# A change to a kernel

A Trainium2 kernel in Tile. Each change is traced through the code before it is run; then its result is given, and at the end why.

## The inputs

The reference program's inputs, by name, type and shape:

~~~text
x: float32 [16, 1024, 256]
adj: int32 [1024, 1024]
L0_gnn_mlp1_w: float32 [256, 512]
L0_gnn_mlp1_b: float32 [512]
L0_gnn_mlp2_w: float32 [512, 256]
L0_gnn_mlp2_b: float32 [256]
L0_gnn_W_fc: float32 [512, 512]
L0_gnn_a_fc: float32 [1024, 1]
L0_gnn_W_hand: float32 [256, 256]
L0_gnn_a_hand: float32 [512, 1]
L1_gnn_W: float32 [256, 256]
L1_gnn_a: float32 [512, 1]
~~~

## The kernel

This version passes the check below. Parts that the changes do not touch are left out, as marked.

~~~python
from contextlib import ExitStack
import concourse.bass as bass
import concourse.tile as tile
from concourse import mybir
from concourse._compat import with_exitstack
from concourse.masks import make_identity
F32 = mybir.dt.float32
BF16 = mybir.dt.bfloat16
I32 = mybir.dt.int32
U8 = mybir.dt.uint8
AF = mybir.ActivationFunctionType
OP = mybir.AluOpType
AX = mybir.AxisListType
PSUM = bass.MemoryType.PSUM
P = 128
HALF = 512
BIG = 1.0e30
EPS = 1e-5
SLOPE_A = 0.2
# ... lines 20 to 25 left out
def fast_path(ctx: ExitStack, tc: tile.TileContext, alarm, x, adj, w1, b1, w2, b2, w_fc, a_fc,
              w_hand, a_hand, w_l1, a_l1, out):
    nc = tc.nc
    NB, N, F = x.shape
    H = w1.shape[1]
    NT = N // P
    FC = F // P
    HC = H // P
    NH = N // HALF
    TH = HALF // P
    R = H + 2
    K = H + 1
    const = ctx.enter_context(tc.tile_pool(name="const", bufs=1))
    big = ctx.enter_context(tc.tile_pool(name="big", bufs=1))
    work = ctx.enter_context(tc.tile_pool(name="work", bufs=2))
    small = ctx.enter_context(tc.tile_pool(name="small", bufs=3))
    psum = ctx.enter_context(tc.tile_pool(name="psum", bufs=1, space=PSUM))
    dram = ctx.enter_context(tc.tile_pool(name="dram", bufs=1, space=bass.MemoryType.DRAM))
    def mm_psum(name):
        return psum.tile([P, HALF], F32, tag="mm", name=name, bufs=4)
    def tr_psum(name):
        return psum.tile([P, HALF], F32, tag="tr", name=name, bufs=2)
    def bc_psum(name):
        return psum.tile([P, NH * HALF], F32, tag="bc", name=name, bufs=1)
# ... lines 50 to 64 left out
    nc.gpsimd.affine_select(out=upto, in_=upto, pattern=[[1, P]], compare_op=OP.is_ge, fill=0.0,
                            base=0, channel_multiplier=-1)
    after = const.tile([P, P], F32, name="after")
# ... lines 68 to 76 left out
    def attention_weight(src, vec, kc, fo, parts, name):
        per = fo // parts
        extra = 2 // parts
        lo = 0 if parts == 2 else extra
# ... lines 81 to 89 left out
    def weight_columns(t, a_bc, kc, fo, parts):
        per = fo // parts
        lo = 0 if parts == 2 else 2
# ... lines 93 to 106 left out
    wfc_sb, wfc_columns = attention_weight(w_fc, a_fc, HC, H, 2, "wfc_sb")
    adj_sb = []
    for lo, n, tag, bufs in ((0, 4, "resT", 2), (4, 2, "onat", 1), (6, 2, "x", 3)):
        if tag == "x":
            x_second = load_x(1, "xn")
        a_t = big.tile([P, n, N], I32, tag=tag, name=f"adj_{lo}", bufs=bufs)
# ... lines 113 to 116 left out
    wh_sb, wh_columns = attention_weight(w_hand, a_hand, FC, F, 1, "wh_sb")
    wl_sb, wl_columns = attention_weight(w_l1, a_l1, FC, F, 1, "wl_sb")
# ... lines 119 to 121 left out
    def less_columns():
# ... lines 123 to 128 left out
    sorted_d = [nc.dram_tensor(f"sorted{k}", [N, R], F32, kind="Internal").ap() for k in range(2)]
    fine_d = [dram.tile([N + 1, 2 * K], F32, name=f"fine{k}") for k in range(2)]
    coarse_d = [dram.tile([P + 1, 2 * K], F32, name=f"coarse{k}") for k in range(2)]
    zero = work.tile([1, K], F32, tag="carry", name="zero", bufs=2)
# ... lines 133 to 141 left out
    def build_masks(t):
        a_t = adj_sb[t]
        valid = work.tile([P, N], BF16, tag="part", name=f"valid_{t}")
        count = small.tile([P, 1], F32, tag="count", name=f"count_{t}")
        nc.vector.tensor_scalar(valid, a_t, 0.0, None, op0=OP.is_gt, op1=OP.add, accum_out=count)
        junk = work.tile([P, N], U8, tag="junk", name=f"low_{t}", bufs=1)
        nc.scalar.activation(junk, a_t, AF.Relu, scale=-1.0, accum_out=wrong[:, 0, t:t + 1])
# ... lines 149 to 156 left out
    PAIR = 2 * P
    NQ = N // PAIR
    ATT = 8
    def at(lo, hi, steps):
        for i, step in enumerate(steps):
            table.append((lo + (hi - lo) * i / len(steps), len(table), step))
# ... lines 163 to 166 left out
    def cols(t2d, first=0, n=None):
        n = t2d.shape[1] if n is None else n
        return [t2d[:, first + u:first + u + 1] for u in range(n)]
    def row_broadcast(dst, col):
        for u in range(len(col)):
            nc.tensor.transpose(dst[:, u * P:(u + 1) * P], col[u].to_broadcast([P, P]), ident)
    class Norm:
# ... lines 174 to 193 left out
        def turn(self, t):
            h, u = divmod(t, TH)
            if self.hT is None:
                self.hT = big.tile([P, FC, N], F32, tag="hT", name=f"hT{self.name}", bufs=2)
# ... lines 198 to 206 left out
        def stats_steps(self, h):
            return [partial(self.stats, t) for t in tiles(h)] + [partial(self.root, h)]
        def turn_at(self, t0, h, ahead=2.5):
            at(t0 - ahead, t0 - ahead + 1.6, [partial(self.center, t) for t in tiles(h)])
            at(t0, t0 + 0.1, [partial(self.turn, t) for t in tiles(h)])
# ... lines 212 to 215 left out
    class Masked:
# ... lines 217 to 222 left out
        def project(self, t):
# ... lines 224 to 229 left out
            hT = self.get_hT()
# ... lines 231 to 234 left out
        def extremes(self):
            f2 = self.hm[:, :, 1]
            self.ext = small.tile([P, 2], F32, tag="ext", name=f"ext{self.name}")
            nc.vector.tensor_reduce(self.ext[:, 0:1], f2, AX.X, OP.max)
            nc.vector.tensor_reduce(self.ext[:, 1:2], f2, AX.X, OP.min)
        def vectors(self):
            slope = self.slope
            f1, f2 = self.hm[:, :, 0], self.hm[:, :, 1]
            ext_ps = tr_psum(f"extps{self.name}")
            row_broadcast(ext_ps[:, :2 * P], cols(self.ext))
            top = small.tile([P, 4], F32, tag="top", name=f"top{self.name}")
            nc.vector.tensor_reduce(top[:, 0:1], ext_ps[:, :P], AX.X, OP.max)
            nc.vector.tensor_reduce(top[:, 1:2], ext_ps[:, P:2 * P], AX.X, OP.min)
            g = small.tile([P, NT], F32, tag="g", name=f"g{self.name}")
            nc.vector.tensor_scalar(g, f1, top[:, 0:1], 0.0, op0=OP.add, op1=OP.max)
            nc.vector.tensor_scalar(top[:, 2:3], top[:, 0:1], slope - 1.0, None, op0=OP.mult)
            nc.vector.tensor_scalar(top[:, 3:4], top[:, 0:1], -slope, None, op0=OP.mult)
            nc.vector.scalar_tensor_tensor(trouble[:, 1:2], top[:, 0:1], top[:, 1:2],
                                           trouble[:, 1:2], op0=OP.subtract, op1=OP.max)
            self.qwd = qwd = small.tile([P, 3, NT], F32, tag="qwd", name=f"qwd{self.name}")
            nc.scalar.activation(qwd[:, 0, :], g, AF.Exp, scale=slope - 1.0)
            nc.scalar.activation(qwd[:, 1, :], f2, AF.Exp, bias=top[:, 2:3], scale=1.0 - slope)
            nc.scalar.activation(qwd[:, 2, :], f2, AF.Exp, bias=top[:, 3:4], scale=slope)
            nc.vector.tensor_scalar_max(qwd[:, 1, :], qwd[:, 1, :], W_MIN)
            nc.vector.tensor_scalar_max(qwd[:, 2, :], qwd[:, 2, :], D_MIN)
        def row(self):
            rows_ps = bc_psum(f"rowsps{self.name}")
            row_broadcast(rows_ps, cols(self.qwd[:, 0, :]))
            self.rows = work.tile([P, N], F32, tag="rows", name=f"rows{self.name}")
            nc.scalar.copy(self.rows, rows_ps)
        def scale(self, j):
            h = self.hm[:, j, 2:2 + F + self.ONES]
            nc.scalar.activation(h, h, AF.Copy, scale=self.qwd[:, 2, j:j + 1])
        def weight(self, q, j):
            a_t = big.tile([P, PAIR], F32, tag="att", name=f"att{self.name}_{q}_{j}", bufs=ATT)
            nc.vector.scalar_tensor_tensor(a_t, self.rows[:, q * PAIR:(q + 1) * PAIR],
                                           self.qwd[:, 1, j:j + 1],
                                           edge[:, j, q * PAIR:(q + 1) * PAIR], op0=OP.max,
                                           op1=OP.mult)
            self.att[q, j] = a_t
        def product(self, q, j):
            for t in (2 * q, 2 * q + 1):
                if j == 0:
                    self.out[t] = mm_psum(f"o{self.name}_{t}")
                nc.tensor.matmul(self.out[t][:, :F + self.ONES],
                                 lhsT=self.att[q, j][:, (t % 2) * P:(t % 2 + 1) * P],
                                 rhs=self.hm[:, j, 2:2 + F + self.ONES], start=(j == 0),
                                 stop=(j == NT - 1))
    class Gnn0(Masked):
        ONES = 2
        def finish(self, t):
            ps, name = self.out[t], f"{self.name}_{t}"
            rec = small.tile([P, 2], F32, tag="rec2", name=f"rec{name}")
            nc.vector.reciprocal(rec, ps[:, F:F + 2])
            e = work.tile([P, F], F32, tag="e2", name=f"e{name}", bufs=3)
            pos = work.tile([P, F], F32, tag="e1", name=f"pos{name}")
            nc.scalar.activation(e, ps[:, :F], AF.Relu, scale=rec[:, 1:2])
            nc.scalar.activation(pos, ps[:, :F], AF.Relu, scale=rec[:, 0:1])
            self.out[t] = e, pos
        def combine(self, t, o_nat):
            e, pos = self.out[t]
            nc.scalar.activation(e, e, AF.Exp, scale=-1.0)
            nc.scalar.activation(e, e, AF.Exp, bias=neg1)
# ... lines 298 to 300 left out
        def update(self, t, xt):
            nc.vector.scalar_tensor_tensor(xt[:, t, :], self.out[t], 0.0, xt[:, t, :], op0=OP.max,
                                           op1=OP.add)
    class Gnn1(Masked):
        def finish(self, t):
            ps = self.out[t]
            rec = small.tile([P, 1], F32, tag="rec1", name=f"rec{self.name}_{t}")
            nc.vector.reciprocal(rec, ps[:, F:F + 1])
            r = work.tile([P, F], F32, tag="e1", name=f"r{self.name}_{t}")
            nc.scalar.activation(r, ps[:, :F], AF.Relu, scale=rec)
# ... lines 311 to 313 left out
        def store(self, h, xt, b):
            nc.sync.dma_start(out[b, h * HALF:(h + 1) * HALF, :].rearrange("(t p) f -> p t f", p=P),
                              xt[:, h * TH:(h + 1) * TH, :])
    class Dense:
        def __init__(self, b):
            self.b = b
            self.resT = self.h_nat = self.oT = self.o_nat = None
            self.hps = {}
            self.writers, self.readers = [], []
            self.parts = {}
            self.got = {}
            self.dens = {}
        def mlp1(self, h, c, hT):
            if self.resT is None:
                self.resT = big.tile([P, HC, N], F32, tag="resT", name=f"resT_{self.b}", bufs=2)
            ps = mm_psum(f"m1_{self.b}_{h}_{c}")
            for kc in range(FC):
                nc.tensor.matmul(ps, lhsT=w1_sb[:, kc, c * P:(c + 1) * P],
                                 rhs=hT[:, kc, h * HALF:(h + 1) * HALF],
                                 start=(kc == 0), stop=(kc == FC - 1))
            nc.scalar.activation(self.resT[:, c, h * HALF:(h + 1) * HALF], ps, AF.Relu,
                                 bias=b1_sb[:, c:c + 1])
        def project(self, t, g):
            if self.h_nat is None:
                self.h_nat = big.tile([P, NT, 2, F + 1], F32, tag="seq", name=f"hnat_{self.b}",
                                      bufs=2)
                self.fs = small.tile([P, 2, NT], F32, tag="fs", name=f"fs_{self.b}")
            ps = mm_psum(f"h_{self.b}_{t}_{g}")
            for kc in range(HC):
                nc.tensor.matmul(ps[:, :F + 1], lhsT=self.resT[:, kc, t * P:(t + 1) * P],
                                 rhs=wfc_sb[:, kc, g, :], start=(kc == 0), stop=(kc == HC - 1))
            nc.scalar.copy(self.h_nat[:, t, g, :], ps[:, :F + 1])
            if g == 0:
                nc.gpsimd.tensor_copy(self.fs[:, 0, t:t + 1], self.h_nat[:, t, 0, F:])
                nc.gpsimd.memset(self.h_nat[:, t, 0, F:], 1.0)
        def columns(self):
            nc.vector.tensor_copy(self.fs[:, 1, :], self.h_nat[:, :, 1, F])
            self.ext = small.tile([P, 1], F32, tag="extd", name=f"extd_{self.b}")
            nc.vector.tensor_reduce(self.ext, self.fs[:, 1, :], AX.X, OP.max)
        def row(self):
            b, ext = self.b, self.ext
            r2_ps = bc_psum(f"r2ps_{b}")
            row_broadcast(r2_ps, cols(self.fs[:, 1, :]))
            self.r2 = work.tile([P, N], F32, tag="rows", name=f"r2_{b}")
            nc.scalar.copy(self.r2, r2_ps)
            ext_ps = tr_psum(f"extdps_{b}")
            row_broadcast(ext_ps[:, :P], [ext])
            self.top = small.tile([P, 3], F32, tag="topd", name=f"topd_{b}")
            nc.vector.tensor_reduce(self.top[:, 0:1], ext_ps[:, :P], AX.X, OP.max)
            nc.vector.tensor_scalar(self.top[:, 1:2], self.top[:, 0:1], -1.0, None, op0=OP.mult)
            nc.vector.tensor_scalar(self.top[:, 2:3], self.top[:, 0:1], -SLOPE_A, None,
                                    op0=OP.mult)
# ... lines 366 to 368 left out
        def rank(self, t):
            r2, rank = self.r2, self.ranks
            s = self.fs[:, 1, t:t + 1]
            junk = work.tile([P, N], U8, tag="junk", name=f"junk_{self.b}_{t}", bufs=1)
            if t:
                nc.vector.tensor_scalar(junk[:, :t * P], r2[:, :t * P], s, None, op0=OP.is_le,
                                        op1=OP.add, accum_out=rank[:, 0, t:t + 1])
            nc.vector.tensor_scalar(junk[:, t * P:], r2[:, t * P:], s, None, op0=OP.is_lt,
                                    op1=OP.add, accum_out=rank[:, 1, t:t + 1])
            nc.vector.scalar_tensor_tensor(junk[:, t * P:(t + 1) * P], r2[:, t * P:(t + 1) * P], s,
                                           after, op0=OP.is_equal, op1=OP.mult,
                                           accum_out=rank[:, 2, t:t + 1])
            nc.vector.scalar_tensor_tensor(self.place[:, t:t + 1], rank[:, 0, t:t + 1],
                                           rank[:, 1, t:t + 1], rank[:, 2, t:t + 1], op0=OP.add,
                                           op1=OP.add)
        def scatter(self, t):
            made = nc.gpsimd.indirect_dma_start(
                out=sorted_d[self.b % 2],
                out_offset=bass.IndirectOffsetOnAxis(ap=self.place[:, t:t + 1], axis=0),
                in_=self.h_nat[:, t].rearrange("p g f -> p (g f)"), in_offset=None)
            if self.b >= 2:
                for reader in dense[self.b - 2].readers:
                    wait_for(made, reader, "the buffer is read")
            for other in self.writers:
                tc.declare_no_dep(made.ins, other.ins, query=mybir.DependencyQuery.ANY_SYNC,
                                  reason="distinct rows")
            self.writers.append(made)
        def query(self):
            f1 = self.fs[:, 0, :]
            self.q = small.tile([P, NT], F32, tag="qd", name=f"qd_{self.b}")
            nc.vector.tensor_scalar(self.q, f1, self.top[:, 0:1], 0.0, op0=OP.add, op1=OP.max)
            nc.scalar.activation(self.q, self.q, AF.Exp, scale=SLOPE_A - 1.0)
            self.signs = small.tile([P, NT], F32, tag="signs", name=f"signs_{self.b}")
        def sign(self, t):
            junk = work.tile([P, N], mybir.dt.int8, tag="junk2", name=f"junk2_{self.b}_{t}",
                             bufs=1)
            nc.scalar.activation(junk, self.r2, AF.Sign, bias=self.fs[:, 0, t:t + 1],
                                 accum_out=self.signs[:, t:t + 1])
        def count(self):
            self.k = k = small.tile([P, 2, NT], I32, tag="k", name=f"k_{self.b}")
            nc.vector.tensor_scalar(k[:, 0, :], self.signs, -0.5, N / 2, op0=OP.mult, op1=OP.add)
            nc.vector.tensor_scalar(k[:, 1, :], k[:, 0, :], 3, None, op0=OP.arith_shift_right)
        def read_sorted(self):
            self.xs = big.tile([P, NT, R], F32, tag="seq", name=f"xs_{self.b}", bufs=2)
            rows = sorted_d[self.b % 2].rearrange("(p r) f -> p r f", p=P)
            for h in range(2):
                reader = nc.sync.dma_start(self.xs[:, half(h)], rows[:, half(h)])
                for made in self.writers:
                    wait_for(reader, made, "rows of the buffer")
                self.readers.append(reader)
        def sums_begin(self):
            b = self.b
            self.bd = small.tile([P, 2, NT], F32, tag="bd", name=f"bd_{b}")
            self.tt = big.tile([P, NT, K], F32, tag="seq", name=f"tt_{b}", bufs=2)
            self.all_t = work.tile([P, K], F32, tag="part", name=f"all_{b}")
            nc.gpsimd.memset(self.tt[:, 0, :], 0.0)
        def sums_weights(self, h):
            f2 = self.xs[:, half(h), K]
            nc.scalar.activation(self.bd[:, 1, half(h)], f2, AF.Exp, bias=self.top[:, 2:3],
                                 scale=SLOPE_A)
            nc.scalar.activation(self.bd[:, 0, half(h)], f2, AF.Exp, bias=self.top[:, 1:2],
                                 scale=1.0)
        def sum_before(self, r):
            xs, bd, tt = self.xs, self.bd, self.tt
            if r == 0:
                nc.vector.tensor_scalar(tt[:, 1, :], xs[:, 0, :K], bd[:, 1, 0:1], None, op0=OP.mult)
            else:
                nc.vector.scalar_tensor_tensor(tt[:, r + 1, :] if r + 1 < NT else self.all_t,
                                               xs[:, r, :K], bd[:, 1, r:r + 1], tt[:, r, :],
                                               op0=OP.mult, op1=OP.add)
        def write_before(self):
            nc.sync.dma_start(fine_d[self.b % 2][:N, :K].rearrange("(p r) f -> p r f", p=P),
                              self.tt)
        def sum_behind(self, r):
            xs, bd = self.xs, self.bd
            if r == NT - 1:
                nc.vector.tensor_scalar(xs[:, r, :K], xs[:, r, :K], bd[:, 0, r:r + 1], None,
                                        op0=OP.mult)
            else:
                nc.vector.scalar_tensor_tensor(xs[:, r, :K], xs[:, r, :K], bd[:, 0, r:r + 1],
                                               xs[:, r + 1, :K], op0=OP.mult, op1=OP.add)
        def write_behind(self):
            nc.sync.dma_start(fine_d[self.b % 2][:N, K:].rearrange("(p r) f -> p r f", p=P),
                              self.xs[:, :, :K])
        def carry(self, s):
            lhsT, total = ((upto, self.all_t), (after, self.xs[:, 0, :]))[s]
            carry = work.tile([P, K], F32, tag="carry", name=f"carry_{self.b}_{s}", bufs=2)
            for lo, n in ((0, F + 1), (F + 1, F)):
                ps = mm_psum(f"carry_{self.b}_{s}_{lo}")
                nc.tensor.matmul(ps[:, :n], lhsT=lhsT, rhs=total[:, lo:lo + n], start=True,
                                 stop=True)
                nc.scalar.copy(carry[:, lo:lo + n], ps[:, :n])
            coarse = coarse_d[self.b % 2]
            nc.sync.dma_start(coarse[:P, K:] if s else coarse[1:P + 1, :K], carry)
        def gather(self, h, coarse, u):
            if h not in self.got:
                self.got[h] = big.tile([P, TH, 2 * K], F32, tag="seq", name=f"got_{self.b}_{h}",
                                       bufs=2)
            t = h * TH + u
            nc.gpsimd.indirect_dma_start(
                out=self.got[h][:, u, :], out_offset=None,
                in_=(coarse_d if coarse else fine_d)[self.b % 2][:, :],
                in_offset=bass.IndirectOffsetOnAxis(ap=self.k[:, coarse, t:t + 1], axis=0),
                **({"compute_op": OP.add} if coarse else {}))
        def share(self, h):
            got = self.got[h]
            qh = self.q[:, h * TH:(h + 1) * TH]
            den = self.dens[h] = small.tile([P, 2, TH], F32, tag="den", name=f"den_{self.b}_{h}")
            nc.vector.tensor_mul(den[:, 0, :], got[:, :, F], qh)
            nc.vector.tensor_add(den[:, 0, :], den[:, 0, :], got[:, :, K + F])
            nc.vector.reciprocal(den[:, 0, :], den[:, 0, :])
            nc.vector.tensor_mul(den[:, 1, :], den[:, 0, :], qh)
        def mean(self, h, u):
            got, den, name = self.got[h], self.dens[h], f"{self.b}_{h}_{u}"
            part = work.tile([P, K], F32, tag="part", name=f"part_{name}")
            nc.scalar.activation(part, got[:, u, :K], AF.Copy, scale=den[:, 1, u:u + 1])
# ... lines 485 to 490 stand in the diff
            for u in range(TH):
                nc.tensor.transpose(ps[:, u * P:(u + 1) * P], self.hps[h, u][:, lo:lo + P], ident)
            e = work.tile([P, HALF], F32, tag="e2", name=f"e_{self.b}_{h}_{c}", bufs=3)
            nc.vector.tensor_scalar_min(e, ps, 0.0)
            nc.scalar.activation(e, e, AF.Exp)
            nc.scalar.activation(e, e, AF.Exp, bias=neg1)
            self.parts[h, c] = ps, e
        def merge_end(self, h, c):
            ps, e = self.parts.pop((h, c))
            dst = self.resT[:, c, h * HALF:(h + 1) * HALF]
            nc.vector.scalar_tensor_tensor(e, ps, 0.0, e, op0=OP.max, op1=OP.add)
            nc.gpsimd.tensor_add(dst, dst, e)
        def mlp2(self, h, c):
            if self.oT is None:
                self.oT = big.tile([P, FC, N], F32, tag="hT", name=f"oT_{self.b}", bufs=2)
            ps = mm_psum(f"m2_{self.b}_{h}_{c}")
            for kc in range(HC):
                nc.tensor.matmul(ps, lhsT=w2_sb[:, kc, c * P:(c + 1) * P],
                                 rhs=self.resT[:, kc, h * HALF:(h + 1) * HALF],
                                 start=(kc == 0), stop=(kc == HC - 1))
            nc.scalar.activation(self.oT[:, c, h * HALF:(h + 1) * HALF], ps, AF.Relu,
                                 bias=b2_less[:, c:c + 1])
        def natural(self, q):
            if self.o_nat is None:
                self.o_nat = big.tile([P, NT, F], F32, tag="onat", name=f"onat_{self.b}", bufs=1)
            ps = tr_psum(f"on_{self.b}_{q}")
            for u in range(2):
                for c in range(FC):
                    t = 2 * q + u
                    nc.tensor.transpose(ps[:, u * F + c * P:u * F + (c + 1) * P],
                                        self.oT[:, c, t * P:(t + 1) * P], ident)
            nc.scalar.activation(self.o_nat[:, 2 * q:2 * q + 2, :],
                                 ps.rearrange("p (u f) -> p u f", u=2), AF.Identity, bias=neg1)
    PERIOD = 142.0
    BETWEEN = (86.0, 88.3, 90.6, 92.9, 94.7, 96.4, 97.5, 99.5)
    xn = {0: x_first, 1: x_second}
    xs = {}
    norm1, norm2, dense, gnn0, gnn1 = {}, {}, {}, {}, {}
    def load_first(b):
        xn[b] = load_x(b, "xn")
    def load_again(b):
        xs[b] = load_x(b, "x")
    for b in range(NB):
        dense[b] = Dense(b)
        norm1[b] = Norm(lambda b=b: xn[b], b, 0)
        norm2[b] = Norm(lambda b=b: xs[b], b, 1)
        gnn0[b] = Gnn0(lambda b=b: dense[b].oT, wh_sb, SLOPE_A, b, "a")
        gnn1[b] = Gnn1(lambda b=b: norm2[b].hT, wl_sb, SLOPE_B, b, "b")
    def each(f, *ranges):
        out = [()]
        for r in ranges:
            out = [o + (i,) for o in out for i in r]
        return [partial(f, *o) for o in out]
    def first_norm(t0, b):
        n = norm1[b]
        at(t0 - 29.5, t0 - 28.5, n.stats_steps(0))
        at(t0 - 13, t0 - 9, n.stats_steps(1))
        n.turn_at(t0 - 22, 0, 4)
        n.turn_at(t0 + 0.2, 1, 4)
    def first_mlp(t0, b):
        d = dense[b]
        steps = [lambda h=h, c=c: d.mlp1(h, c, norm1[b].hT) for h in range(NH) for c in range(HC)]
        at(t0 + 0.7, t0 + 8, steps[:HC])
        at(t0 + 78.1, t0 + 85, steps[HC:])
    def dense_rows(t0, b):
        for t in range(NT):
            at(t0 + BETWEEN[t], t0 + BETWEEN[t], [partial(dense[b].project, t, 1)])
    def dense_begin(t0, b):
        d = dense[b]
        at(t0 - 38.5, t0 - 38.5, [d.columns])
        at(t0 - 31.5, t0 - 31.5, [d.row])
        at(t0 - 28, t0 - 12, each(d.rank, range(NT)))
        at(t0 - 33, t0 - 30.5, [partial(d.project, t, 0) for t in range(2)])
        at(t0 - 21, t0 - 8, [partial(d.project, t, 0) for t in range(2, NT)])
        scatter_steps.append(d.scatter)
        at(t0 - 18.5, t0 - 4.5, each(scatter_steps[-1], range(NT)))
        at(t0 - 6, t0 - 6, [d.query])
        at(t0 - 4, t0 - 4, [d.read_sorted])
    def dense_sums(t0, b):
        d = dense[b]
        at(t0 - 3, t0 - 3, [d.sums_begin])
        at(t0 + 8.5, t0 + 28, each(d.sign, range(NT)))
        for h in range(2):
            at(t0 + 6.5 + 4 * h, t0 + 6.5 + 4 * h, [partial(d.sums_weights, h)])
            at(t0 + 7.5 + 5 * h, t0 + 12.5 + 5 * h, each(d.sum_before, tiles(h)))
        at(t0 + 18, t0 + 18, [d.write_before])
# ... lines 577 to 595 stand in the diff
        at(t0 + 141.9, t0 + 141.9, [m.extremes])
    def weights(m, q, lo, hi):
        at(lo, hi, each(m.weight, [q], range(NT)))
    def masked_first(t0, b):
        m, n = gnn0[b], norm2[b]
        at(t0 + 1, t0 + 1, [m.vectors])
        at(t0 + 4, t0 + 4, [m.row])
        at(t0 + 4.5, t0 + 10, each(m.scale, range(NT)))
        weights(m, 0, t0 + 5.5, t0 + 10)
        at(t0 + 3, t0 + 3, [partial(load_again, b)])
        at(t0 + 4.5, t0 + 11, each(dense[b].natural, range(NT // 2)))
        at(t0 + 11, t0 + 39, each(m.product, range(NQ), range(NT)))
        for q in range(1, NQ):
            weights(m, q, t0 + 5.5 + 7 * q, t0 + 12 + 7 * q)
        for t in range(NT):
            lo = t0 + 18.2 + 7 * (t // 2) + 0.6 * (t % 2)
            at(lo, lo, [partial(m.finish, t)])
            at(lo + 1.2, lo + 1.2, [lambda t=t: m.combine(t, dense[b].o_nat)])
            at(lo + 5.2, lo + 5.2, [lambda t=t: m.update(t, xs[b])])
            at(lo + 9, lo + 9, [partial(n.stats, t)])
        for h in range(NH):
            at(t0 + 36 + 15 * h, t0 + 36 + 15 * h, [partial(n.root, h)])
    def second_norm(t0, b):
        n, m = norm2[b], gnn1[b]
        n.turn_at(t0 + 53.3, 0)
        n.turn_at(t0 + 67.3, 1)
        at(t0 + 71, t0 + 78, each(m.project, range(NT)))
        at(t0 + 78.5, t0 + 78.5, [m.extremes])
        at(t0 + 82, t0 + 82, [m.vectors])
        at(t0 + 113, t0 + 125, each(m.scale, range(NT)))
    def masked_second(t0, b):
        m = gnn1[b]
        at(t0 + 31.5, t0 + 31.5, [m.row])
        at(t0 + 39, t0 + 67, each(m.product, range(NQ), range(NT)))
        for q in range(NQ):
            weights(m, q, t0 + 33.5 + 7 * q, t0 + 38.9 + 7 * q)
        for t in range(NT):
            lo = t0 + 46.2 + 7 * (t // 2) + 0.6 * (t % 2)
            at(lo, lo, [partial(m.finish, t)])
            at(lo + 1.5, lo + 1.5, [lambda t=t: m.update(t, xs[b])])
        for h in range(NH):
# ... lines 637 to 662 stand in the diff
        base = b * PERIOD
        masked_first(base, b)
        second_norm(base, b)
        masked_second(base + PERIOD, b)
        if b + 1 < NB:
            dense_sums(base, b + 1)
            dense_end(base, b + 1)
        if b + 2 < NB:
            first_mlp(base, b + 2)
            dense_rows(base, b + 2)
            dense_begin(base + PERIOD, b + 2)
        if b + 3 < NB:
            at(base + 73, base + 73, [partial(load_first, b + 3)])
            first_norm(base + PERIOD, b + 3)
    scatters, last = [], None
    engine = mybir.EngineType
    with tc.manual_schedule(engines={engine.PE, engine.DVE, engine.Activation, engine.SP}):
        for _, _, step in sorted(table, key=lambda entry: entry[:2]):
            traced = nc.cur_bb.bb.instructions
            n = len(traced)
            step()
            is_scatter = getattr(step, "func", None) in scatter_steps
            for ins in traced[n:]:
                if ins.engine != engine.Pool:
                    continue
                before = [] if last is None else [last]
                if is_scatter:
                    scatters.append(ins)
                else:
                    before, scatters, last = before + scatters, [], ins
                for other in before:
                    tc.add_manual_dep(ins, other.name,
                                      mybir.DependencyInfo(mybir.DependencyClass.NoSync,
                                                           mybir.DependencyReason.DATA),
                                      reason="order of GpSimd")
    nc.vector.tensor_reduce(trouble[:, 0:1], wrong.rearrange("p s t -> p (s t)"), AX.X, OP.max)
    nc.vector.tensor_scalar(trouble[:, 0:1], trouble[:, 0:1], 0.0, None, op0=OP.is_gt)
    nc.vector.tensor_scalar(trouble[:, 1:2], trouble[:, 1:2], SPREAD, None, op0=OP.is_gt)
    nc.vector.tensor_max(trouble[:, 0:1], trouble[:, 0:1], trouble[:, 1:2])
    all_ps = tr_psum("all_ps")
    row_broadcast(all_ps[:, :P], [trouble[:, 0:1]])
    nc.vector.tensor_reduce(trouble[:, 1:2], all_ps[:, :P], AX.X, OP.max)
    nc.vector.tensor_copy(alarm, trouble[0:1, 1:2])
@with_exitstack
def general_path(ctx: ExitStack, tc: tile.TileContext, x, adj, w1, b1, w2, b2, w_fc, a_fc,
                  w_hand, a_hand, w_l1, a_l1, out):
    nc = tc.nc
    NB, N, F = x.shape
    H = w1.shape[1]
    NT = N // P
    FC = F // P
    HC = H // P
    NH = N // HALF
    TH = HALF // P
    const = ctx.enter_context(tc.tile_pool(name="const", bufs=1))
    big = ctx.enter_context(tc.tile_pool(name="big", bufs=1))
    work = ctx.enter_context(tc.tile_pool(name="work", bufs=2))
    small = ctx.enter_context(tc.tile_pool(name="small", bufs=3))
    psum = ctx.enter_context(tc.tile_pool(name="psum", bufs=1, space=PSUM))
    def mm_psum(name):
        return psum.tile([P, HALF], F32, tag="mm", name=name, bufs=4)
    def tr_psum(name):
        return psum.tile([P, HALF], F32, tag="tr", name=name, bufs=2)
    def bc_psum(name):
        return psum.tile([P, NH, HALF], F32, tag="bc", name=name, bufs=1)
    def load_x(b):
        xt = big.tile([P, NT, F], F32, tag="x", name=f"x_{b}", bufs=2)
# ... lines 730 to 744 left out
    b1_sb = const.tile([P, HC], F32, name="b1_sb")
# ... lines 746 to 750 left out
    def attention_weight(src, vec, kc, fo, parts, first, name):
        per = fo // parts
        t = const.tile([P, kc, parts, per + first], F32, name=name)
        for g in range(parts):
# ... lines 755 to 757 left out
        a_bc = big.tile([P, 2, fo], F32, tag="hnat", name=name + "_a", bufs=1)
        nc.sync.dma_start(a_bc.rearrange("p s f -> p (s f)"), broadcast_rows(vec, 2 * fo))
        for s in range(2):
            col = t[:, :, s, 0] if parts == 2 else t[:, :, 0, s]
            for c in range(kc):
                acc = small.tile([P, 2], F32, tag="wacc", name="wacc")
                for g in range(parts):
                    junk = work.tile([P, HALF], F32, tag="w", name="wjunk")
                    nc.vector.scalar_tensor_tensor(
                        junk[:, :per], t[:, c, g, first:], 1.0,
                        a_bc[:, s, g * per:(g + 1) * per], op0=OP.mult, op1=OP.mult,
                        accum_out=acc[:, g:g + 1])
                if parts == 2:
# ... lines 771 to 774 left out
    wfc_sb = attention_weight(w_fc, a_fc, HC, H, 2, 1, "wfc_sb")
    w2_sb = const.tile([P, HC, F], F32, name="w2_sb")
# ... lines 777 to 779 left out
    valid = [const.tile([P, NT, N], U8, name=f"valid{k}") for k in range(2)]
    masked = [const.tile([P, NT, N], U8, name=f"masked{k}") for k in range(2)]
    empty = [const.tile([P, NT], F32, name=f"empty{k}") for k in range(2)]
    def build_masks(t):
        for h in range(NH):
            a_t = work.tile([P, HALF], I32, tag="w", name="adj_t")
            nc.sync.dma_start(a_t, adj[t * P:(t + 1) * P, h * HALF:(h + 1) * HALF])
            for k, cmp in enumerate((OP.is_gt, OP.not_equal)):
                nc.vector.tensor_scalar(valid[k][:, t, h * HALF:(h + 1) * HALF], a_t, 0.0, None,
                                        op0=cmp)
        for k in range(2):
            some = small.tile([P, 1], F32, tag="some", name="some")
            nc.vector.tensor_reduce(some, valid[k][:, t, :], AX.X, OP.max)
            nc.vector.tensor_scalar(empty[k][:, t:t + 1], some, 1.0, BIG, op0=OP.subtract,
                                    op1=OP.mult)
            miss = work.tile([P, N], BF16, tag="e1", name="miss")
            nc.vector.tensor_scalar(miss, valid[k][:, t, :], 0.0, some, op0=OP.is_equal,
                                    op1=OP.mult)
# ... lines 798 to 801 left out
    def norm_transpose(xt, b, which):
# ... lines 803 to 810 left out
        hT = big.tile([P, FC, N], F32, tag="hT", name=f"hT{which}_{b}", bufs=2)
        for h in range(NH):
            ps = [tr_psum(f"nt{which}_{b}_{h}_{c}") for c in range(FC)]
            for u in range(TH):
                t = h * TH + u
                hn = work.tile([P, F], F32, tag="hn", name=f"hn{which}_{b}_{t}")
                nc.vector.tensor_scalar(hn, xt[:, t, :], mv[:, t, 0:1], rstd[:, t:t + 1],
                                        op0=OP.subtract, op1=OP.mult)
                for c in range(FC):
                    nc.tensor.transpose(ps[c][:, u * P:(u + 1) * P], hn[:, c * P:(c + 1) * P], ident)
            for c in range(FC):
                nc.scalar.activation(hT[:, c, h * HALF:(h + 1) * HALF], ps[c], AF.Relu)
        return hT
    def row_broadcast(dst, col):
        for u in range(len(col)):
            nc.tensor.transpose(dst[:, u * P:(u + 1) * P], col[u].to_broadcast([P, P]), ident)
    def cols(t2d, first=0, n=None):
        n = t2d.shape[1] if n is None else n
        return [t2d[:, first + u:first + u + 1] for u in range(n)]
    def dense_attention(h_nat, b, resT):
        f1, f2 = h_nat[:, :, 0, 0], h_nat[:, :, 1, 0]
        r2 = bc_psum(f"r2d_{b}")
        row_broadcast(r2.rearrange("p a n -> p (a n)"),
                      [h_nat[:, t, 1, 0:1] for t in range(NT)])
        top = small.tile([P, 3], F32, tag="top", name=f"top_{b}")
        nc.vector.tensor_reduce(top[:, 0:1], r2.rearrange("p a n -> p (a n)"), AX.X, OP.max)
        nc.vector.tensor_scalar(top[:, 1:2], top[:, 0:1], -1.0, None, op0=OP.mult)
        nc.vector.tensor_scalar(top[:, 2:3], top[:, 0:1], -SLOPE_A, None, op0=OP.mult)
        bd = small.tile([P, 2, NT], F32, tag="bd", name=f"bd_{b}")
        nc.scalar.activation(bd[:, 0, :], f2, AF.Exp, bias=top[:, 1:2], scale=1.0)
        nc.scalar.activation(bd[:, 1, :], f2, AF.Exp, bias=top[:, 2:3], scale=SLOPE_A)
        s = small.tile([P, NT], F32, tag="s", name=f"s_{b}")
        nc.vector.tensor_scalar(s, f1, top[:, 0:1], None, op0=OP.add)
        m = small.tile([P, NT], F32, tag="m", name=f"m_{b}")
        nc.vector.scalar_tensor_tensor(m, s, SLOPE_A, s, op0=OP.mult, op1=OP.max)
        ac = small.tile([P, 2, NT], F32, tag="ac", name=f"ac_{b}")
        nc.vector.tensor_sub(ac[:, 0, :], s, m)
        nc.vector.scalar_tensor_tensor(ac[:, 1, :], s, SLOPE_A, m, op0=OP.mult, op1=OP.subtract)
        nc.scalar.activation(ac, ac, AF.Exp)
        for h in range(NH):
            rows_ps = bc_psum(f"rows_{b}_{h}")
            row_broadcast(rows_ps[:, 0, :], cols(ac[:, 0, :], h * TH, TH))
            row_broadcast(rows_ps[:, 1, :], cols(ac[:, 1, :], h * TH, TH))
            rows = work.tile([P, 2, HALF], F32, tag="rows", name=f"rowsd_{b}_{h}")
            nc.scalar.copy(rows, rows_ps)
            att = []
            part = work.tile([P, HALF], F32, tag="part", name=f"part_{b}_{h}", bufs=1)
            for j in range(NT):
                w = work.tile([P, HALF], F32, tag="w", name=f"wd_{b}_{h}_{j}")
                nc.scalar.activation(w, rows[:, 1, :], AF.Copy, scale=bd[:, 1, j:j + 1])
                a_t = big.tile([P, HALF], F32, tag="att", name=f"attd_{b}_{h}_{j}", bufs=16)
                nc.vector.scalar_tensor_tensor(a_t, rows[:, 0, :], bd[:, 0, j:j + 1], w,
                                               op0=OP.mult, op1=OP.max)
                if j == 1:
                    nc.vector.tensor_add(part, att[0], a_t)
# ... lines 866 to 869 left out
            def products(c):
                accs[c] = mm_psum(f"acc_{b}_{h}_{c}")
                lo = 1 + (c % 2) * P
# ... lines 873 to 880 left out
            rec = small.tile([P, TH], F32, tag="rec", name=f"rec_{b}_{h}")
# ... lines 882 to 886 left out
            for c in range(HC):
# ... lines 888 to 890 left out
                hp = work.tile([P, HALF], F32, tag="e1", name=f"hp_{b}_{h}_{c}")
# ... lines 892 to 898 left out
    def project(hT, w_sb, kc, name):
# ... lines 900 to 908 left out
    def masked_attention(hm, k, slope, name, finish):
        f1, f2 = hm[:, :, 0], hm[:, :, 1]
# ... lines 911 to 917 left out
        nc.scalar.activation(g, r2f, AF.Identity, bias=lift[:, 1:2])
# ... lines 919 to 933 left out
        for h in range(NH):
# ... lines 935 to 937 left out
            rows = work.tile([P, 2, HALF], F32, tag="rows", name=f"rows_{name}_{h}")
            nc.scalar.copy(rows, rows_ps)
            att = []
            for j in range(NT):
                w = work.tile([P, HALF], F32, tag="w", name=f"w_{name}_{h}_{j}")
                nc.scalar.activation(w, rows[:, 1, :], AF.Identity, bias=sf2[:, j:j + 1])
                a_t = big.tile([P, HALF], F32, tag="att", name=f"att_{name}_{h}_{j}", bufs=16)
                nc.vector.scalar_tensor_tensor(a_t, rows[:, 0, :], hm[:, j, 1:2], w, op0=OP.add,
                                               op1=OP.max)
                nc.vector.scalar_tensor_tensor(a_t, masked[k][:, j, h * HALF:(h + 1) * HALF], -BIG,
                                               a_t, op0=OP.mult, op1=OP.min)
# ... lines 949 to 956 left out
    def mlp1(hT, b):
        resT = big.tile([P, HC, N], F32, tag="resT", name=f"resT_{b}", bufs=1)
        for h in range(NH):
            for c in range(HC):
                ps = mm_psum(f"m1_{b}_{h}_{c}")
                for kc in range(FC):
                    nc.tensor.matmul(ps, lhsT=w1_sb[:, kc, c * P:(c + 1) * P],
                                     rhs=hT[:, kc, h * HALF:(h + 1) * HALF],
                                     start=(kc == 0), stop=(kc == FC - 1))
                nc.scalar.activation(resT[:, c, h * HALF:(h + 1) * HALF], ps, AF.Relu,
                                     bias=b1_sb[:, c:c + 1])
        return resT
    def fc_tile(b):
        return big.tile([P, NT, 2, F + 1], F32, tag="hnat", name=f"hnat_{b}", bufs=1)
# ... lines 971 to 978 left out
    def mlp2(resT, b):
        oT = big.tile([P, FC, N], F32, tag="hT", name=f"oT_{b}", bufs=2)
        for h in range(NH):
            for c in range(FC):
# ... lines 983 to 987 left out
                nc.scalar.activation(oT[:, c, h * HALF:(h + 1) * HALF], ps, AF.Relu,
                                     bias=b2_sb[:, c:c + 1])
# ... lines 990 to 1001 left out
    def finish_gnn0(xt, o_nat, b):
        def finish(t, ps):
            rec = small.tile([P, 1], F32, tag="rec1", name=f"rec0_{b}_{t}")
# ... lines 1005 to 1015 left out
    def finish_gnn1(xt, b):
        def finish(t, ps):
            rec = small.tile([P, 1], F32, tag="rec1", name=f"rec1_{b}_{t}")
# ... lines 1019 to 1028 left out
    h_nat = fc_tile(0)
    project_fc(resT, h_nat, 0, range(NT))
    for b in range(NB):
# ... lines 1032 to 1042 left out
        if more:
            h_nat = fc_tile(b + 1)
# ... lines 1045 to 1049 left out
def two_layer_gat(tc, *args):
    nc = tc.nc
    with tc.tile_pool(name="alarm", bufs=1) as pool:
# ... lines 1053 to 1075 left out
~~~

## The check

Each version is built for the chip and then run in the instruction-level simulator with its race detector on. The run must end, and the outputs must be finite and agree with the reference within bounds. A version can fail by a data race, a semaphore race, a deadlock, NaN or inf, wrong values, a read of memory that it has not written, or a refusal by the build. The simulator fills memory that was never written with NaN and refuses most reads of bytes that still belong to an earlier tile. Tile gives a tile its slot at its first write; tiles of one tag take their slots in the order in which the code first writes them, while other ready work may be reordered; a deadlock over slots is found when the kernel is built.

## Change 1, to the kernel above

~~~diff
--- before.py
+++ after.py
@@ -485,6 +485,46 @@
             hp = self.hps[h, u] = work.tile([P, K], F32, tag="hp", name=f"hp_{name}", bufs=TH)
             nc.vector.scalar_tensor_tensor(hp, got[:, u, K:], den[:, 0, u:u + 1], part,
                                            op0=OP.mult, op1=OP.add)
+        def vectors(self):
+            b, f1, f2 = self.b, self.fs[:, 0, :], self.fs[:, 1, :]
+            ext_ps = tr_psum(f"extdps_{b}")
+            row_broadcast(ext_ps[:, :P], [self.ext])
+            top = small.tile([P, 3], F32, tag="topd", name=f"topd_{b}")
+            nc.vector.tensor_reduce(top[:, 0:1], ext_ps[:, :P], AX.X, OP.max)
+            nc.vector.tensor_scalar(top[:, 1:2], top[:, 0:1], -1.0, None, op0=OP.mult)
+            nc.vector.tensor_scalar(top[:, 2:3], top[:, 0:1], -SLOPE_A, None, op0=OP.mult)
+            self.q = small.tile([P, NT], F32, tag="qd", name=f"qd_{b}")
+            nc.vector.tensor_scalar(self.q, f1, top[:, 0:1], 0.0, op0=OP.add, op1=OP.max)
+            nc.scalar.activation(self.q, self.q, AF.Exp, scale=SLOPE_A - 1.0)
+            self.bd = small.tile([P, 2, NT], F32, tag="bd", name=f"bd_{b}")
+            nc.scalar.activation(self.bd[:, 0, :], f2, AF.Exp, bias=top[:, 1:2])
+            nc.scalar.activation(self.bd[:, 1, :], f2, AF.Exp, bias=top[:, 2:3], scale=SLOPE_A)
+        def query_row(self):
+            q_ps = bc_psum(f"qps_{self.b}")
+            row_broadcast(q_ps, cols(self.q))
+            self.rows = work.tile([P, N], F32, tag="rows", name=f"rowsd_{self.b}")
+            nc.scalar.copy(self.rows, q_ps)
+        def weight(self, q, j):
+            a_t = self.got[q, j] = big.tile([P, PAIR], F32, tag="att",
+                                            name=f"attd_{self.b}_{q}_{j}", bufs=ATT)
+            nc.vector.tensor_scalar(a_t, self.rows[:, q * PAIR:(q + 1) * PAIR],
+                                    self.bd[:, 1, j:j + 1], self.bd[:, 0, j:j + 1],
+                                    op0=OP.mult, op1=OP.max)
+        def product(self, t, j):
+            for g in range(2):
+                if j == 0:
+                    self.parts[t, g] = mm_psum(f"od_{self.b}_{t}_{g}")
+                nc.tensor.matmul(self.parts[t, g][:, :F + 1],
+                                 lhsT=self.got[t // 2, j][:, (t % 2) * P:(t % 2 + 1) * P],
+                                 rhs=self.h_nat[:, j, g, :], start=(j == 0), stop=(j == NT - 1))
+        def product_mean(self, t):
+            a, b = self.parts[t, 0], self.parts[t, 1]
+            rec = small.tile([P, 1], F32, tag="rec1", name=f"recd_{self.b}_{t}")
+            nc.vector.reciprocal(rec, a[:, F:F + 1])
+            hp = self.hps[divmod(t, TH)] = work.tile([P, K], F32, tag="hp",
+                                                     name=f"hpd_{self.b}_{t}", bufs=TH)
+            nc.scalar.activation(hp[:, :F + 1], a[:, :F + 1], AF.Copy, scale=rec)
+            nc.vector.tensor_scalar(hp[:, F + 1:], b[:, :F], rec, None, op0=OP.mult)
         def merge(self, h, c):
             ps = tr_psum(f"hpT_{self.b}_{h}_{c}")
             lo = c * P + (c >= HC // 2)
@@ -577,19 +617,24 @@
         at(t0 + 18, t0 + 32, each(d.sum_behind, range(NT - 1, -1, -1)))
         at(t0 + 32, t0 + 32, [d.write_behind])
         at(t0 + 33, t0 + 33, [d.count])
-        at(t0 + 49, t0 + 49, each(d.carry, range(2)))
+        at(t0 + 50.5, t0 + 50.5, each(d.carry, range(2)))
     def dense_end(t0, b):
-        d, m = dense[b], gnn0[b]
+        d = dense[b]
         for h in range(NH):
             at(t0 + 48 + 4 * h, t0 + 52 + 4 * h, each(d.gather, [h], [0], range(TH)))
             at(t0 + 58 + 7 * h, t0 + 65 + 7 * h, each(d.gather, [h], [1], range(TH)))
-            lo = t0 + 78 + 6 * h
+            lo = t0 + 78 + 13.4 * h
             at(lo, lo, [partial(d.share, h)])
             lo = t0 + 78.2 + 14 * h
             at(lo, lo + 1.5, each(d.mean, [h], range(TH)))
-            lo = t0 + 85 + 13.2 * h
-            at(lo, lo + 9.2, each(d.merge, [h], range(HC)))
-            at(lo + 2.5, lo + 11.7, each(d.merge_end, [h], range(HC)))
+        for h in range(NH):
+            merges(t0 + 85 + 13.2 * h, d, h)
+        second_mlp(t0, b)
+    def merges(lo, d, h):
+        at(lo, lo + 9.2, each(d.merge, [h], range(HC)))
+        at(lo + 2.5, lo + 11.7, each(d.merge_end, [h], range(HC)))
+    def second_mlp(t0, b):
+        d, m = dense[b], gnn0[b]
         for i, lo in enumerate((102.5, 104.8, 113, 116.5)):
             at(t0 + lo, t0 + lo, [partial(d.mlp2, i // FC, i % FC)])
         at(t0 + 135, t0 + 142, each(m.project, range(NT)))
@@ -637,26 +682,39 @@
             at(t0 + 56 + 14 * h, t0 + 56 + 14 * h, [lambda h=h: m.store(h, xs[b], b)])
     base = -1 * PERIOD
     n, d = norm1[0], dense[0]
-    at(base - 80, base - 76, n.stats_steps(0) + n.stats_steps(1))
-    n.turn_at(base - 73, 0, 2)
-    n.turn_at(base - 72.5, 1, 2)
-    at(base - 72, base - 72, [wfc_columns])
-    at(base - 72, base - 57, [lambda h=h, c=c: d.mlp1(h, c, norm1[0].hT)
-                              for h in range(NH) for c in range(HC)])
-    at(base - 63.5, base - 44, each(build_masks, range(NT)))
-    at(base - 57, base - 43, each(d.project, range(NT), [1]))
-    at(base - 43.5, base - 43.5, [wh_columns, wl_columns])
-    at(base - 28, base - 28, [less_columns])
-    dense_begin(base, 0)
+    at(base - 29, base - 25, n.stats_steps(0) + n.stats_steps(1))
+    n.turn_at(base - 22, 0, 2)
+    n.turn_at(base - 21.5, 1, 2)
+    at(base - 21, base - 21, [wfc_columns])
+    at(base - 21, base - 6, [lambda h=h, c=c: d.mlp1(h, c, norm1[0].hT)
+                             for h in range(NH) for c in range(HC)])
+    at(base - 12.5, base + 7, each(build_masks, range(NT)))
+    at(base - 6, base + 8, each(d.project, range(NT), [1]))
+    at(base + 8, base + 22, each(d.project, range(NT), [0]))
+    at(base + 12, base + 12, [d.columns])
+    at(base + 12, base + 12, [wh_columns, wl_columns])
     n = norm1[1]
-    at(base - 11, base - 7, n.stats_steps(0) + n.stats_steps(1))
-    n.turn_at(base - 3, 0, 2)
-    n.turn_at(base - 2.5, 1, 2)
-    first_mlp(base, 1)
-    dense_sums(base, 0)
-    dense_end(base, 0)
-    at(base + 10, base + 10, [partial(load_first, 2)])
-    dense_rows(base, 1)
+    at(base + 14, base + 20, n.stats_steps(0) + n.stats_steps(1))
+    n.turn_at(base + 23, 0, 2)
+    n.turn_at(base + 23.5, 1, 2)
+    steps = [lambda h=h, c=c: dense[1].mlp1(h, c, norm1[1].hT)
+             for h in range(NH) for c in range(HC)]
+    at(base + 24, base + 38, steps)
+    at(base + 25, base + 25, [d.vectors])
+    at(base + 28, base + 28, [d.query_row])
+    at(base + 39, base + 39, [less_columns])
+    for t in range(NT):
+        lo = base + 40 + 7.1 * t
+        at(lo, lo + 7, each(d.product, [t], range(NT)))
+        at(lo + 8.2 + 1.6 * (t == TH), lo + 8.2 + 1.6 * (t == TH), [partial(d.product_mean, t)])
+    for q in range(NQ):
+        lo = base + 33 + 14.2 * q + 2.5 * (q > 0)
+        at(lo, lo + 6, each(d.weight, [q], range(NT)))
+    merges(base + 71, d, 0)
+    merges(base + 99.2, d, 1)
+    second_mlp(base, 0)
+    at(base + 30, base + 30, [partial(load_first, 2)])
+    at(base + 97, base + 110, each(dense[1].project, range(NT), [1]))
     first_norm(base + PERIOD, 2)
     dense_begin(base + PERIOD, 1)
     for b in range(NB):
~~~

### Trace

1. The hunks in order, taking F=256, H=512, N=1024, so NT=8, HC=4, TH=4, NQ=4, K=513.
 - New `Dense.vectors`, `query_row`, `weight`, `product`, `product_mean`: tags tr, topd, qd, bd, bc, rows, att (8), mm (4), rec1, hp (4).
 - `carry` moves from t0+49 to t0+50.5.
 - `share(1)` moves from t0+84 to t0+91.4. The merge steps go into `merges`, mlp2 and the Gnn0 steps into `second_mlp`.
 - The start-up for batch 0 is rewritten. The `dense_begin(base, 0)`, `dense_sums(base, 0)`, `dense_end(base, 0)`, `first_mlp(base, 1)` and `dense_rows(base, 1)` calls go. The projections of batch 1 for g=1 now run at base+97 to base+110.

2. Layout of the direct product. `weight` forms max(row·bd1, bd0) over [128,256], with two F32 pointer scalars. The Trainium skill's VectorE page asks only that they share a dtype. `product` writes 257 fp32 columns, 1028 bytes, inside one 2048-byte bank. `hp[:, :F + 1]` is 257 columns and `hp[:, F + 1:]` is 256, together K=513. `merge` reads from c·128 plus one for c≥2, which skips the denominator column. The ones come from `nc.gpsimd.memset(self.h_nat[:, t, 0, F:], 1.0)`. The shapes agree.

3. Do `vectors` and `query_row` come after their inputs? `project(t,1)` for batch 0 runs at base−6+1.75t, last at base+6.25. `columns` is at base+12. `project(t,0)` ends with the step at base+20.25. `vectors` is at base+25 and `query_row` at base+28. Every producer is traced first.

4. att slots: `weight(0,j)` is at 33+0.75j. `weight(1,j)` is at 49.7+0.75j and reuses the slot read by `product(1,j)` at 47.1+0.875j. For j=7 that is 54.95 against 53.225, so the read is traced first. `product(2,7)` at 60.3 follows its weight. For q=3, weights start at 78.1, and `product(5,0)` is at 75.5. The pattern repeats by 14.2, so no cycle arises.

5. mm banks: `product(t,0)` takes two. t=0 takes two at 40, t=1 two at 47.1, and t=2 needs the first pair at 54.2, read by `product_mean(0)` at 48.2. At t=4 the mean is at 68.4+9.8=78.2, before `product(6,0)` at 82.6. The last mean is at 97.9. Accumulation groups have separate banks.

6. hp slots: can `product_mean(4)` overwrite an hp that merge still reads? `merge(0,3)` is at 71+6.9=77.9, before 78.2. `mean(3)` at 69.5 precedes the first merge at 71, and `mean(7)` at 97.9 precedes the second set at 99.2. The keys of `self.parts` are reused as (h,c), but (0,g) and (1,g) were last read at 48.2 and 55.3.

7. tr banks in `merges`: `merge(0,2)` at 75.6 needs the bank read by `merge_end(0,0)` at 73.5, and `merge(0,3)` at 77.9 needs that of `merge_end(0,1)` at 75.8. Two banks suffice.

8. Moved steps: `carry` at 50.5 reads `self.xs[:, 0, :]`; the coarse gathers begin at 58, and got_1 first needs a seq slot at 52. `share(1)` at 91.4 precedes `mean(1,0)` at 92.2. In `scatter` for b=2 the reader list of batch 0 is empty, which fits, since batch 0 never used the sorted buffer.

9. Batch 1 hT and resT: norm1[1] turns at base+23 and 23.5, and mlp1 runs from 24, before any projection at 97. The resT slot of adj_0 has its last `build_masks` read near base−5.2. hT of batch 2 at base+120 follows mlp1, which ends by 38.

10. Does `columns` of batch 1 follow all its projections? The removed `dense_rows(base, 1)` had its last projection at base+99.5. The new line is `at(base + 97, base + 110, each(dense[1].project, range(NT), [1]))`. With `lo + (hi - lo) * i / len(steps)` the times are base+97, 98.625, 100.25, 101.875, 103.5, 105.125, 106.75 and 108.375.
 `dense_begin(base + PERIOD, 1)` is kept, and places `d.columns` at t0−38.5, which is base+142−38.5 = base+103.5. The tie with t=4 is settled by table index, and the projection was entered first. So t=0..4 are traced before `columns`, and t=5, 6, 7 after.

11. Could anything reorder this? The loop runs `sorted(table, ...)` and calls each step then, so dependencies are recorded in that order. `columns` issues `nc.vector.tensor_copy(self.fs[:, 1, :], self.h_nat[:, :, 1, F])`, reading all eight t. The only writer of those elements is `nc.scalar.copy(self.h_nat[:, t, g, :], ps[:, :F + 1])`. For t=5..7 it becomes a later write that must wait for this read, not a producer.
 h_nat_1 got its slot at the t=0 write. Column F of g=1 for t=5 lies at byte 5·2056+2052=12332 of a 16448-byte row, and nothing has written it for this tile.

12. What are the bytes? tag `seq` has two slots, and h_nat_0 occupied one. If h_nat_1 lands there, the bytes are the earlier tile's. In the other slot they are most likely never written; users of `seq` in the left-out lines are not visible. Either way the read is of bytes this tile never wrote. Should it slip through, the NaN goes on into `tensor_reduce` and the ranks.

13. Weighing: steps 2 to 9 show no cycle, bank conflict or layout error. Step 10 is certain on every schedule, since it follows from trace order. The forecast is a read of unwritten or stale bytes of hnat_1 by the copy in `columns`; NaN seen first on the way is the second possibility.

Verdict before the run: it reads memory that it has not written, or goes out of bounds (chance of passing: 4 in 100).

### Result

The version read memory that it had not written, or went out of bounds.

~~~text
RuntimeError: Attempt to read data for sbuf tensor hnat_1_1011 (id: 196) accessed memory that's partially uninitialized
~~~

## Trying a fix

Step 10 found it: the uninitialized tensor hnat_1_1011 is batch 1's `h_nat`, read by `columns` at base+103.5 while projections 5, 6 and 7 (base+105.125 to base+108.375) are still untraced. Ending their window at base+103 supplies all eight first and leaves `dense_begin` shared unchanged.

~~~diff
--- before.py
+++ after.py
@@ -715,5 +715,5 @@
     second_mlp(base, 0)
     at(base + 30, base + 30, [partial(load_first, 2)])
-    at(base + 97, base + 110, each(dense[1].project, range(NT), [1]))
+    at(base + 97, base + 103, each(dense[1].project, range(NT), [1]))
     first_norm(base + PERIOD, 2)
     dense_begin(base + PERIOD, 1)
~~~

The step becomes 0.75, so the last projection is at base+102.25, before `columns` at 103.5 and `mlp2` at 102.5. The first two can take the mm pair that `product_mean(6)` read at 90.8, and the third comes after `product_mean(7)` at 97.9. Each projection is copied out in its own step, so four banks suffice. A fault in later steps or left-out lines that this stop hid remains the main risk. Chance of passing: 86 in 100.

The patched version passed the check.

The patched version passed; it was not run on a chip. That bears out step 10 and shows no second fault that this check catches. It cures the fault: all eight projections are now traced before `columns`, so its copy waits for them. It gives up over half the window that the change chose: 6 units remain of 13. The other printed place is `d.columns`: moved between base+108.375 and `d.row` at base+110.5, it would also follow every projection, though that was not run.

## Why change 1 failed

The deciding rule comes from the code: the table order is the program order, and a dependency reaches back only to writes already traced. A producer traced after its reader can only be ordered behind that read.

In the passing kernel the last value of `BETWEEN`, 99.5, protected the same `d.columns`. The message names the tensor and not the reader. Of the printed steps that read batch 1's `h_nat`, only `columns` changes its place against the moved projections in the patch, and the patched version passed, so the reader is the copy in `columns`. The fault would be real on a chip too (not run): the copy can take leftover bytes, which feed the maximum, the ranks and the scatter positions.

The trace in hindsight. The forecast was right, and by the right cause. Steps 10 and 11 decided it and hold: the times recount, and the late `nc.scalar.copy` is rightly treated as a later write. Byte 12332 of 16448 also recounts.

Step 12 left open which `seq` slot the tile gets, and the forecast did not depend on it. The message's wording fits never-written bytes rather than another tile's. The tie in step 10 does not matter, since t=5 to 7 come later either way.

To carry over. When producers in a time-sorted step table are rescheduled, compute each producer's time with the table's own formula, and check that every consumer of what it writes, kept or moved, comes later in the table, including consumers placed relative to the next period. At equal times the step entered first goes first.
